# A change to a kernel

A Trainium2 kernel in raw Bass. Each change is traced through the code before it is run; then its result is given, and at the end why.

## The inputs

From the reference program:

~~~python
kernel_name = 'mk_adaln_d2_jaxref_r8_9cf02e'
~~~

The reference program's inputs, by name, type and shape:

~~~text
L0_attn_x: float32 [8, 256, 128]
L0_attn_wq: float32 [128, 8, 128]
L0_attn_wk: float32 [128, 8, 128]
L0_attn_wv: float32 [128, 8, 128]
L0_attn_wo: float32 [8, 128, 128]
L0_ffn_q_nw: float32 [255, 128]
L0_ffn_q_nb: float32 [255]
L0_ffn_q_w1: float32 [256, 128, 16]
L0_ffn_q_b1: float32 [256, 16]
L0_ffn_q_w2: float32 [256, 16, 128]
L0_ffn_q_b2: float32 [256, 128]
L0_ffn_k_nw: float32 [255, 128]
L0_ffn_k_nb: float32 [255]
L0_ffn_k_w1: float32 [256, 128, 16]
L0_ffn_k_b1: float32 [256, 16]
L0_ffn_k_w2: float32 [256, 16, 128]
L0_ffn_k_b2: float32 [256, 128]
L0_ffn_v_nw: float32 [255, 128]
L0_ffn_v_nb: float32 [255]
L0_ffn_v_w1: float32 [256, 128, 16]
L0_ffn_v_b1: float32 [256, 16]
L0_ffn_v_w2: float32 [256, 16, 128]
L0_ffn_v_b2: float32 [256, 128]
L0_ffn_f_nw: float32 [255, 128]
L0_ffn_f_nb: float32 [255]
L0_ffn_f_w1: float32 [256, 128, 16]
L0_ffn_f_b1: float32 [256, 16]
L0_ffn_f_w2: float32 [256, 16, 128]
L0_ffn_f_b2: float32 [256, 128]
L0_c: float32 [8, 128]
L0_wmod: float32 [128, 768]
L1_attn_W_in: float32 [128, 512]
L1_attn_conv_w: float32 [256, 4]
L1_attn_conv_b: float32 [256]
L1_attn_W_x: float32 [256, 96]
L1_attn_W_dt: float32 [64, 256]
L1_attn_b_dt: float32 [256]
L1_attn_A_log: float32 [256, 16]
L1_attn_D: float32 [256]
L1_attn_W_out: float32 [256, 128]
L1_ffn_Wqkv: float32 [6, 128, 3072]
L1_ffn_q_scale: float32 [6, 64]
L1_ffn_k_scale: float32 [6, 64]
L1_ffn_Wo: float32 [6, 1024, 128]
L1_ffn_ln_g: float32 [6, 128]
L1_ffn_ln_b: float32 [6, 128]
L1_ffn_W1: float32 [6, 128, 682]
L1_ffn_b1: float32 [6, 682]
L1_ffn_W2: float32 [6, 341, 128]
L1_ffn_b2: float32 [6, 128]
L1_c: float32 [8, 128]
L1_wmod: float32 [128, 768]
~~~

## The kernel

This version passes the check below. Parts that the changes do not touch are left out, as marked.

~~~python
import itertools
import math
import numpy as np
import concourse.bass as bass
from concourse import mybir
from contextlib import ExitStack
F32 = mybir.dt.float32
BF16 = mybir.dt.bfloat16
ALU = mybir.AluOpType
ACT = mybir.ActivationFunctionType
AX = mybir.AxisListType
NB, T, D = 8, 256, 128
NT = T // 128
# ... lines 14 to 16 left out
DI, NS, DTR, KC = 256, 16, 64, 4
# ... lines 18 to 24 left out
    def __init__(self, sem, per, credit=0):
        self.sem, self.per, self.credit = sem, per, credit
    def at(self, it, k, lag=0):
        return it * self.per + (k + self.credit - lag)
class Banks:
    def __init__(self, nc, ctx):
        self.ps = ctx.enter_context(nc.psum_tensor("ps", [128, 8, 512], F32))
        self.filled = [ctx.enter_context(nc.semaphore(f"filled{b}")) for b in range(8)]
        self.drained = [ctx.enter_context(nc.semaphore(f"drained{b}")) for b in range(8)]
        self.base_filled, self.base_drained = [0] * 8, [0] * 8
class Jobs:
    def __init__(self, banks, plan, iterations):
        self.banks, self.iterations, self.at = banks, iterations, {}
# ... lines 38 to 43 left out
    def out(self, name):
        return self.banks.ps[:, self.at[name][0], :]
    def free(self, it, name):
        b, _, before = self.at[name]
        return self.banks.drained[b], it * self.nd[b] + (self.banks.base_drained[b] + before + 1)
    def filled(self, it, name):
        b, n, _ = self.at[name]
        return self.banks.filled[b], it * self.nf[b] + (self.banks.base_filled[b] + n)
    def taken(self, it, name):
        sem, n = self.free(it, name)
        return sem, n + 1
    def sem_filled(self, name):
        return self.banks.filled[self.at[name][0]]
    def sem_drained(self, name):
        return self.banks.drained[self.at[name][0]]
# ... lines 59 to 64 left out
        self.nc, self.ctx, self.dram = nc, ctx, dram
        self.banks = Banks(nc, ctx)
# ... lines 67 to 73 left out
    def sb(self, ctx, name, shape, dt=F32):
        return ctx.enter_context(self.nc.sbuf_tensor(name, shape, dt))
    def sem(self, name):
        return self.ctx.enter_context(self.nc.semaphore(name))
# ... lines 78 to 81 left out
def spread(ap, n, at=1):
# ... lines 83 to 87 left out
        sb = lambda *a: core.sb(ctx, *a)
        self.core = core
        self.c, self.s = sb("c", [128, 2, NB]), sb("s", [128, 2, NB])
        self.wmod, self.sign = sb("wmod", [128, 2, 6 * D]), sb("sign", [128, 2, NB])
        self.mod_in, self.x_in, self.filled, self.silu, self.mod_ready = (
            core.sem(n) for n in ("prep_mod_in", "prep_x_in", "prep_filled", "prep_silu", "prep_mod"))
        self.jobs = Jobs(core.banks, [("mod0", 0, 1), ("mod1", 1, 1)], 1)
# ... lines 95 to 105 left out
        core, nc = self.core, self.core.nc
# ... lines 107 to 121 left out
        nc, jobs = self.core.nc, self.jobs
# ... lines 123 to 131 left out
        nc, jobs, sign = self.core.nc, self.jobs, self.sign
# ... lines 133 to 150 left out
def attention0(core):
    nc, d = core.nc, core.dram
    with ExitStack() as ctx:
        sb = lambda *a: core.sb(ctx, *a)
# ... lines 155 to 168 left out
        S = lambda n, per, credit=0: Count(core.sem("l0a_" + n), per, credit)
# ... lines 170 to 184 left out
        jobs = Jobs(core.banks, plan, NB + 1)
        made = lambda k, b, i: b + (i + LAG[k]) // H0
        x = core.xT
        not_first = lambda b: not (type(b) is int and b == 0)
# ... lines 189 to 200 left out
        with nc.Block() as block:
# ... lines 202 to 436 left out
            def _(dve):
# ... lines 438 to 465 left out
                def by_sum(b, i):
                    if i % 2:
                        four_ago(dve, b, i)
                    dve.wait_ge(*jobs.filled(made("O", b, i), f"O{i}"))
# ... lines 470 to 475 left out
                    nc.vector.tensor_tensor(Ot[:, i % 4, :, :], o[:, :, 0:D], spread(rsum[:, i % 2, :], D, 2), ALU.mult)\
                        .then_inc(jobs.sem_drained(f"O{i}"), 1)
# ... lines 478 to 481 left out
                def body(it, front, mid):
# ... lines 483 to 486 left out
                    for s in range(H0):
# ... lines 488 to 490 left out
                        head(rotary, s, 3)
                        head(by_sum, s, 6)
                        if s == 7 and mid:
# ... lines 494 to 499 stand in the diff
NETS = ("q", "k", "v", "f")
NCHUNK = 32
CAP = 128
NSPARE = 16
NWIN = NCHUNK + NSPARE
NSLOT = NWIN * CAP
WG = NWIN // 4
NTOK = NB * T
# ... lines 508 to 515 stand in the diff
        sb = lambda *a: core.sb(ctx, *a)
# ... lines 517 to 548 stand in the diff
    with ExitStack() as ctx:
        sb = lambda *a: core.sb(ctx, *a)
        A, Bf, Cf = (sb(n, [128, NTOK]) for n in ("tokens1", "work_b", "work_c"))
        xtok = sb("xtok", [128, NTILE, D])
        bits = sb("bits", [128, NTILE, NCHUNK], BF16)
        pa, pb = (sb(n, [128, NTILE, NCHUNK // 2], BF16) for n in ("path_a", "path_b"))
        C = sb("chunk1", [128, NTILE, NCHUNK], BF16)
        vtok = sb("vtok", [128, NTILE, D])
        got = [Bf[:, :].rearrange("p (i e) -> p i e", e=D), Cf[:, :].rearrange("p (i e) -> p i e", e=D), vtok[:, :, :],
# ... lines 558 to 589 stand in the diff
        plan = []
        for j, n in enumerate(("mean", "var", "xmean", "xvar")):
            plan += [(f"{n}{g}", 4 * (j % 2) + g, 1) for g in range(NG4)]
# ... lines 593 to 602 stand in the diff
        for t in range(S1 + 4):
            plan += step_jobs(t, 0, S1)
        for u in range(NB + 4):
# ... lines 606 to 615 left out
            if u - 4 == NB - 1:
                plan.append(("L3", 7, 1))
        plan += route(3)[1:]
        for t in range(S1, S1 + WG + 4):
            plan += step_jobs(t, S1, S1 + WG)
# ... lines 621 to 627 stand in the diff
        net_of = lambda s: s // WG
        with nc.Block() as block:
            @block.sync
            def _(sp):
                sp.dma_start(kst[:, :], d["rank"]).then_inc(kl, 16)
                core.scan_weights.load(core, sp)
                def fetch(t):
                    n = net_of(t)
                    if t % WG == 0:
                        sp.wait_ge(scattered[n], 16 * NTILE)
                    if t >= NROWS:
                        sp.wait_ge(*filled(f"X{t - NROWS}"))
                    src = R.rows[n % 3][(t % WG) * 512:(t % WG + 1) * 512, :].rearrange("(w s) r -> s w r", s=128)
                    sp.dma_start(rows[:, t % NROWS, :, :], src).then_inc(win_in[t % NROWS], 16)
                def put(s):
# ... lines 643 to 665 stand in the diff
                        fetch(t)
# ... lines 667 to 676 stand in the diff
                            renew(m // WG + 2, part)
                for t in range(S1 + NROWS + 4):
                    step(t, 0, S1)
                for t in range(S1, S1 + WG + NROWS + 4):
                    step(t, S1, S1 + WG)
            @block.tensor
            def _(pe):
# ... lines 684 to 698 left out
                for g in range(NG4):
                    pe.wait_ge(xn_ready, g + 1)
                    pe.wait_ge(*free(f"XT{g}"))
                    for j in range(4):
# ... lines 703 to 708 stand in the diff
                        pe.wait_ge(*free(f"L{n}"))
                    for i in tiles:
                        last = nc.tensor.matmul(out(f"L{n}")[:, i * NCHUNK:(i + 1) * NCHUNK], A[:, tile(i)], R.top[:, n, :], start=True, stop=True)
# ... lines 712 to 721 left out
                def count(n):
                    pe.wait_ge(chunk_ready, n + 1)
# ... lines 724 to 732 left out
                def step(t, lo, hi):
                    def stage(lag):
# ... lines 735 to 790 stand in the diff
                    count(n)
                pe.wait_ge(node_ready, 1)
                for t in range(S1 + 4):
                    step(t, 0, S1)
                for u in range(NB + 4):
                    if u < NB:
                        b = u
                        if b == 0:
                            for n in range(2):
                                pe.wait_ge(fetched[n], 16 * NTILE)
# ... lines 801 to 822 left out
                    if 0 <= b < NB:
                        if b == 0:
                            pe.wait_ge(fetched[2], 16 * NTILE)
# ... lines 826 to 842 left out
                pe.wait_ge(fetched[3], 16 * NTILE)
# ... lines 844 to 849 left out
            def _(act):
# ... lines 851 to 884 left out
                act.sem_inc(xt_ready, 1)
                def step(t, lo, hi):
# ... lines 887 to 911 stand in the diff
                    act.wait_ge(win_out[j], 16 * (S1 // NOUTS))
                for u in range(NB + 5):
                    if u < NB:
                        act.wait_ge(*filled(f"QK{u}"))
                        nc.scalar.activation(xw[:, u % 2, :], out(f"QK{u}"), ACT.Copy).then_inc(sem_drained(f"QK{u}"), 1)
# ... lines 917 to 928 left out
                    if 0 <= b < NB:
                        act.wait_ge(*filled(f"PT{b}"))
                        nc.scalar.activation(ow[:, b % 2, :], out(f"PT{b}"), ACT.Copy).then_inc(sem_drained(f"PT{b}"), 1)
# ... lines 932 to 934 left out
                    if 0 <= b < NB:
                        if b == 0:
                            act.wait_ge(scattered[2], 16 * NTILE)
# ... lines 938 to 947 left out
            def _(pool):
# ... lines 949 to 952 left out
                def scatter(n, pause):
                    pool.wait_ge(slot_ready, n + 1)
                    if n == 0:
                        pool.wait_ge(R.zeroed, 48)
# ... lines 957 to 959 left out
                    for i in range(NTILE):
                        nc.gpsimd.indirect_dma_start(R.rows[n % 3][:, :], bass.IndirectOffsetOnAxis(ap=slot[:, n, i:i + 1], axis=0),
                                                     xtok[:, i, :], None).then_inc(scattered[n], 16)
                        if pause and i % 2 == 1:
                            pool.wait_ge(scattered[n], 16 * (i + 1))
                def gather(n, pause):
                    for j in range(NOUTS):
                        pool.wait_ge(win_out[j], 16 * (WG // NOUTS) * (n + 1))
# ... lines 968 to 981 left out
            def _(dve):
# ... lines 983 to 1019 left out
                def walk(n):
                    dve.wait_ge(*filled(f"L{n}"))
                    nc.vector.tensor_tensor(bits[:, :, :], out(f"L{n}").rearrange("p (i m) -> p i m", m=NCHUNK),
                                            spread(R.top_b[:, n, :], NTILE), ALU.is_gt).then_inc(sem_drained(f"L{n}"), 1)
# ... lines 1024 to 1038 left out
                    dve.sem_inc(chunk_ready, 1)
                def place(n):
# ... lines 1041 to 1061 left out
                    nc.vector.tensor_tensor(t1[:, :, :], ranked(f"RF{n}"), t1[:, :, :], ALU.add).then_inc(sem_drained(f"RF{n}"), 1)
# ... lines 1063 to 1069 left out
                    dve.sem_inc(slot_ready, 1)
                def spare_tables(n):
                    nc.vector.tensor_tensor(t1[:, :, :], spread(spares_to[:, :], NSPARE), spread(spare_no, NCHUNK, 2), ALU.is_le)
                    dve.drain()
                    nc.vector.tensor_reduce(cid[:, :], t1[:, :, :], axis=AX.X, op=ALU.add)
# ... lines 1075 to 1096 stand in the diff
                        n, g = net_of(s), s % WG
# ... lines 1098 to 1113 stand in the diff
                    spare_tables(n)
                for t in range(S1 + 4):
                    step(t, 0, S1)
# ... lines 1117 to 1153 left out
class ScanWeights:
    def __init__(self, core, ctx):
        sb = lambda *a: core.sb(ctx, *a)
# ... lines 1157 to 1162 left out
        self.loads = core.sem("l1a_loads")
    def load(self, core, sp):
        d = core.dram
        for dst, n in ((self.win[:, :], "win"), (self.wx[:, :, :], "wx"), (self.wdt[:, :], "wdt"), (self.wout[:, :, :], "wout"),
                       (self.taps[:, :, :].rearrange("p k c -> p (k c)"), "convw"), (self.cb[:, :], "convb"), (self.bdt[:, :], "bdt"),
                       (self.A[:, :, :], "A_log"), (self.Dp[:, :], "Dp"), (self.sel[:, :], "sel")):
            sp.dma_start(dst, d[n]).then_inc(self.loads, 16)
# ... lines 1170 to 1174 left out
        core.nc.scalar.activation(rates, rates, ACT.Copy, scale=-1.0)
# ... lines 1176 to 1184 left out
        sb = lambda *a: core.sb(ctx, *a)
        self.core = core
        self.wqk, self.wv, self.wo = sb("wqk", [128, 2 * H1 * E1]), sb("wv1", [128, H1 * E1]), sb("wo1", [128, H1 // 2, D])
        self.w1, self.w2, self.par = sb("w1", [128, 2 * FI]), sb("w2", [128, len(FCH), D]), sb("par", [128, 3 + 2 * len(FCH)])
# ... lines 1189 to 1191 left out
        self.loads = core.sem("l1f_loads")
# ... lines 1193 to 1224 left out
def mamba1(core):
    nc, d = core.nc, core.dram
    NG = NS // 2
    with ExitStack() as ctx:
        sb = lambda *a: core.sb(ctx, *a)
        G = core.scan_weights
        win, wx, wdt, wout, wtap, cb, bdt, A, Dp, sel_b = G.win, G.wx, G.wdt, G.wout, G.taps, G.cb, G.bdt, G.A, G.Dp, G.sel_b
        parts2 = sb("parts", [96, 2, T], BF16)
# ... lines 1233 to 1240 left out
        S = lambda n, per, credit=0: Count(core.sem("l1a_" + n), per, credit)
# ... lines 1242 to 1252 left out
        jobs = Jobs(core.banks, [(n, b, 1) for _, n, b in order], NB + 1)
        part_of = {n: p for p, n, _ in order}
        rest, lrs = jobs.out("XD")[DTR:96, T:2 * T], jobs.out("var")[:, T:2 * T]
# ... lines 1256 to 1267 left out
        with nc.Block() as block:
# ... lines 1269 to 1272 left out
            def _(pool):
# ... lines 1274 to 1280 left out
                def read_out(b, g):
                    s = g % 2
                    four = lambda t: t[:, s, :, :, :].rearrange("p k j l -> p k (j l)")
# ... lines 1284 to 1355 left out
                def out(it, b):
                    pe.wait_ge(yy_ready.sem, yy_ready.at(b, 1))
                    pe.wait_ge(*jobs.free(it, "OUT"))
                    for k in range(2):
                        last = nc.tensor.matmul(jobs.out("OUT")[:, 0:T], wout[:, k, :], yy[:, k, :], start=(k == 0), stop=(k == 1))
                    last.then_inc(jobs.sem_filled("OUT"), 1)
# ... lines 1362 to 1406 left out
            def _(act):
# ... lines 1408 to 1465 left out
                def body(it, y, front, mid):
                    b = it - 1
                    xs, sres, parts = xs2[:, y, :, :], sres2[:, y, :, :], parts2[:, y, :]
# ... lines 1469 to 1522 left out
            def _(dve):
# ... lines 1524 to 1540 left out
                def steps(it, dt):
# ... lines 1542 to 1570 left out
                def body(it, y, front, mid):
                    b = it - 1
                    xs, dt, du, parts = xs2[:, y, :, :], dt2[:, y, :, :], du2[:, y, :, :], parts2[:, y, :]
# ... lines 1574 to 1624 left out
def local1(core, store_to):
    nc, d = core.nc, core.dram
    N = L1 * NB
    FC = len(FCH)
    with ExitStack() as ctx:
        sb = lambda *a: core.sb(ctx, *a)
        own = core.local
        wqk, wv, wo, w1, w2, par, Y = own.wqk, own.wv, own.wo, own.w1, own.w2, own.par, own.Y
        scales, rot, wmask, loads = own.scales, own.rot, own.wmask, own.loads
        seen, halves = own.seen, own.halves
        tab = sb("tab", [128, L1, 4, NT, E1])
# ... lines 1636 to 1654 left out
        gl, hid = sb("gl3", [128, FC, T]), sb("hid3", [128, FC, T])
        S = lambda n, per, credit=0: Count(core.sem("l1f_" + n), per, credit)
# ... lines 1657 to 1668 left out
        front_ok, values_ok, mid_ok, late_ok = (core.sem(f"l1f_{n}_weights") for n in ("front", "values", "mid", "late"))
# ... lines 1670 to 1688 left out
        jobs = Jobs(core.banks, [(n, b, 1) for _, n, b in order], N + 2)
        heads_view = lambda ap: ap.rearrange("p (h e) -> p h e", e=EH)
        pairs_view = lambda ap: ap.rearrange("p (a b) -> p a b", b=128)
        not_first = lambda step: not (type(step) is int and step == 0)
# ... lines 1693 to 1700 left out
        with nc.Block() as block:
# ... lines 1702 to 1750 left out
            def _(pe):
# ... lines 1752 to 1772 left out
                def scores(it, t):
# ... lines 1774 to 1783 left out
                    for i in range(H1):
                        j, m = i % 2, i // 2
                        p, n = 64 * j, f"S{t}.{j}"
                        for w in range(4):
                            even, odd = blocks_of(t, w)
                            last = nc.tensor.matmul(jobs.out(n)[w * W:(w + 1) * W, m * 64:(m + 1) * 64],
                                                    qT[p:p + 64, t, m, w * W:(w + 1) * W],
                                                    kT[p:p + 64, even:odd + 1:odd - even, m, :], start=False, stop=(m == H1 // 2 - 1),
                                                    tile_position=(p, w * W))
# ... lines 1793 to 1799 left out
                def turn_weights(it, m, t):
                    pe.wait_ge(weights_ready.sem, weights_ready.at(m, t + 1))
                    for j in range(2):
                        n = f"P{t}.{j}"
                        pe.wait_ge(*jobs.free(it, n))
                        for i in range(4):
                            pair = z[:, t, 8 * j + 2 * i:8 * j + 2 * i + 2, :].rearrange("p s k -> p (s k)")
# ... lines 1807 to 1867 left out
                def normalise():
                    bank = lambda b: core.banks.ps[:, b, :]
# ... lines 1870 to 1874 left out
                def body(it, front, mid, late):
                    m, n = it - 1, it - 2
                    begin = not not_first(it)
                    pair = lambda a: (a + ".0", a + ".1")
# ... lines 1879 to 1923 left out
            def _(act):
# ... lines 1925 to 2005 left out
                def normalise():
                    bank = lambda b: core.banks.ps[:, b, :]
# ... lines 2008 to 2127 left out
            def _(dve):
# ... lines 2129 to 2140 left out
                def center_rest():
                    bank = lambda b: core.banks.ps[:, b, :]
# ... lines 2143 to 2277 left out
        core = Core(nc, ctx, dram)
        core.scan_weights = ScanWeights(core, ctx)
# ... lines 2280 to 2283 left out
        core.local = LocalSetup(core, ctx)
        mamba1(core)
        local1(core, out)
def layouts(v):
# ... lines 2288 to 2290 left out
        a[f"c{i}"] = v[f"L{i}_c"].T
        a[f"wmod{i}"] = v[f"L{i}_wmod"]
    for n in ("wq", "wk"):
# ... lines 2294 to 2300 stand in the diff
    for n in "qkvf":
        w = lambda p: v[f"L0_ffn_{n}_{p}"]
        top_w.append(np.pad(w("nw")[0:NCHUNK - 1].T, ((0, 0), (0, 1))))
        top_b.append(np.broadcast_to(np.pad(w("nb")[0:NCHUNK - 1], (0, 1))[None, :], (128, NCHUNK)))
        nodes = np.zeros((NCHUNK, D, 4, 8), np.float32)
        nodes[chunks, :, chunks % 4, 0:7] = w("nw")[below].transpose(0, 2, 1)
        bound = np.full((4, 8, NCHUNK), -1.0, np.float32)
        bound[chunks % 4, 0:7, chunks] = w("nb")[below]
        bound[chunks % 4, 7, chunks] = 1.0
        bound = np.tile(bound.reshape(32, NCHUNK), (4, 1))
# ... lines 2311 to 2322 stand in the diff
    a["win"], a["wdt"] = m("W_in"), m("W_dt")
    a["wx"], a["wout"], a["A_log"] = two(m("W_x")), two(m("W_out")), two(m("A_log"))
    a["convw"] = np.broadcast_to(m("conv_w").T.reshape(1, KC * DI), (128, KC * DI))
# ... lines 2326 to 2342 left out
def constants():
# ... lines 2344 to 2354 left out
    agree = np.zeros((8, 8), f)
    agree[0, leaf] = 2.0 * b5 - 1
    agree[1 + b5, leaf] = 2.0 * b6 - 1
    agree[3 + 2 * b5 + b6, leaf] = 2.0 * b7 - 1
    agree[7, leaf] = 1.0 - b5 - b6 - b7
# ... lines 2360 to 2366 stand in the diff
    inv_freq = (f(1) / f(10000) ** (pairs / f(E1))).astype(f)
    t = np.arange(T, dtype=f)
    freqs = np.tile(t[:, None] * inv_freq[None, :], 2)
# ... lines 2370 to 2380 left out
def kernel(**inputs):
# ... lines 2382 to 2384 left out
    arrays, dram = {}, {}
    for name, value in {**layouts(inputs), **constants()}.items():
        value = np.ascontiguousarray(value)
        arrays[f"in_{name}"] = value
        dram[name] = nc.dram_tensor(f"in_{name}", value.shape, mybir.dt.from_np(value.dtype), kind="ExternalInput").ap()
# ... lines 2390 to 2393 left out
~~~

## The check

Each version is built for the chip and then run in the instruction-level simulator with its race detector on. The run must end, and the outputs must be finite and agree with the reference within bounds. A version can fail by a data race, a semaphore race, a deadlock, NaN or inf, wrong values, a read of memory that it has not written, or a refusal by the build. The simulator fills memory that was never written with NaN and refuses most reads of bytes that still belong to an earlier tile.

## Change 1, to the kernel above

~~~diff
--- before.py
+++ after.py
@@ -494,6 +494,8 @@
                             add_out(it, it - 1)
                         if s == 0 and front:
                             center(it)
+                        if s >= 4 and not not_first(it):
+                            core.routed.split_piece(nc, dve, s - 4)
                 every_iteration(dve, body)
                 dve.drain()
         jobs.close()
@@ -508,8 +510,8 @@
 NTILE = NTOK // 128
 WROW = 256 + 32
 NROWS, NOUTS = 4, 4
-SPARES = (0, 5, 10, 14, 19, 24, 28, 32, 32, 32, 32, 32, 32)
-RENEW = ((7, 4), (8, 5), (9, 6), (10, 7), (11, 0), (13, 1), (15, 2), (17, 3))
+NPART, NROW = 3, 96
+RENEW = tuple((WG - 1 + g, g) for g in range(8))
 class Routed:
     def __init__(self, core, ctx):
         nc = core.nc
@@ -517,32 +519,52 @@
         self.top, self.top_b = sb("top_w", [128, 4, NCHUNK]), sb("top_b", [128, 4, NCHUNK])
         self.thr = sb("node_thr", [128, 4, NCHUNK + 8])
         self.w = [sb(f"leaves_{i}", [128, NCHUNK, WROW]) for i in range(2)]
-        self.tab = [sb(f"leaftab_{i}", [128, NCHUNK // 4, 2 * 128]) for i in range(2)]
+        self.tabs = sb("leaf_parts", [NROW, 4, NCHUNK // 4, 2 * 128], BF16)
+        wide = self.w[1][:, :, :].rearrange("p c k -> p (c k)")
+        self.whole = wide[:, 0:2048]
+        self.parts = wide[:, 2048:2048 + NPART * 1024].bitcast(BF16).rearrange("p (q m) -> p q m", q=NPART)
         self.zero = sb("zero_row", [128, D])
         self.rows = [nc.dram_tensor(f"rows_{n}", (NSLOT, D), F32, kind="Internal").ap() for n in NETS[:3]]
         self.outs = [nc.dram_tensor(f"outs_{n}", (NSLOT, D), F32, kind="Internal").ap() for n in NETS[:3]]
         self.loads, self.zeroed, self.zero_set = core.sem("routed_loads"), core.sem("routed_zeroed"), core.sem("routed_zero_set")
         self.again = [core.sem(f"routed_again{i}") for i in range(2)]
-        self.total = 16 * (3 + 4)
+        self.whole_in, self.split, self.moved = core.sem("routed_whole_in"), core.sem("routed_split"), core.sem("routed_moved")
+        self.total = 16 * (3 + 2)
     def set_of(self, n):
         return n % 2
     def load_set(self, core, sp, n, sem):
         s = self.set_of(n)
         sp.dma_start(self.w[s][:, :, :], core.dram[f"{NETS[n]}_w"].rearrange("(c p) k -> p c k", p=128)).then_inc(sem, 16)
-        sp.dma_start(self.tab[s][:, :, :], core.dram[f"{NETS[n]}_tabp"].rearrange("p (g k) -> p g k", k=256)).then_inc(sem, 16)
     def load_group(self, core, sp, n, g):
         s = self.set_of(n)
         sp.dma_start(self.w[s][:, 4 * g:4 * g + 4, :],
                      core.dram[f"{NETS[n]}_w"][512 * g:512 * g + 512, :].rearrange("(c p) k -> p c k", p=128)).then_inc(self.again[s], 16)
-        sp.dma_start(self.tab[s][:, g, :], core.dram[f"{NETS[n]}_tabp"][:, 256 * g:256 * g + 256]).then_inc(self.again[s], 16)
+    def split_piece(self, nc, dve, i):
+        c = slice(512 * i, 512 * i + 512)
+        rest, (high, mid, low) = self.whole[:, c], (self.parts[:, q, c] for q in range(NPART))
+        dve.wait_ge(self.whole_in, 16)
+        nc.vector.tensor_copy(high, rest)
+        dve.drain()
+        nc.vector.tensor_tensor(rest, rest, high, ALU.subtract)
+        dve.drain()
+        nc.vector.tensor_copy(mid, rest)
+        dve.drain()
+        nc.vector.tensor_tensor(low, rest, mid, ALU.subtract).then_inc(self.split, 1)
     def load(self, core, sp):
+        sp.dma_start(self.whole, core.dram["tabs"]).then_inc(self.whole_in, 16)
         for t, n in ((self.top, "top_w"), (self.top_b, "top_b"), (self.thr, "thr")):
             sp.dma_start(t[:, :, :], core.dram[n].rearrange("p (n c) -> p n c", n=4)).then_inc(self.loads, 16)
-        for n in range(2):
-            self.load_set(core, sp, n, self.loads)
+        self.load_set(core, sp, 0, self.loads)
         sp.wait_ge(self.zero_set, 1)
         for i in range(3):
             sp.dma_start(self.rows[i].rearrange("(p w) r -> p w r", p=128), spread(self.zero[:, :], NWIN)).then_inc(self.zeroed, 16)
+        sp.wait_ge(self.split, 4)
+        for n in range(4):
+            for q in range(NPART):
+                sp.dma_start(self.tabs[32 * q:32 * q + 32, n, :, :].rearrange("p g k -> p (g k)"), self.parts[32 * n:32 * n + 32, q, :])\
+                    .then_inc(self.moved, 16)
+        sp.wait_ge(self.moved, 16 * 4 * NPART)
+        self.load_set(core, sp, 1, self.loads)
 def routed0(core):
     nc, d, R = core.nc, core.dram, core.routed
     U32 = mybir.dt.uint32
@@ -558,32 +580,36 @@
                Bf[:, :].rearrange("p (i e) -> p i e", e=D)]
         rows = sb("win_rows", [128, NROWS, 4, D])
         xw, hid = sb("win_x", [128, 4, 512]), sb("win_hid", [128, 2, 512])
-        ow, oh = sb("win_out", [128, NOUTS, 512]), sb("win_leaf", [128, 3, 512])
+        ow, oh = sb("win_out", [128, NOUTS, 512]), sb("win_leaf", [NROW, 3, 512], BF16)
         node = sb("win_node", [128, 2, 512], BF16)
-        kst = sb("rank_consts", [128, 4 * NCHUNK + 2 * NSPARE + 4 + 2 * 128])
+        kst = sb("rank_consts", [128, 4 * NCHUNK + 2 * NSPARE + 4 + 128 + NROW])
         first, ones_c, chunk_no = (kst[:, i * NCHUNK:(i + 1) * NCHUNK] for i in range(3))
         fours = kst[:, 3 * NCHUNK:3 * NCHUNK + 7]
         k0 = 4 * NCHUNK
         limits, spare_no = kst[:, k0:k0 + NSPARE - 1], kst[:, k0 + NSPARE:k0 + 2 * NSPARE]
         k0 += 2 * NSPARE
-        quarter, earlier, agree = kst[:, k0:k0 + 4], kst[:, k0 + 4:k0 + 132], kst[:, k0 + 132:k0 + 260]
-        earlier_b, ones_b, mean_b, agree_b = (sb(n, [128, 128], BF16) for n in ("earlier_b", "ones_b", "mean_b", "agree_b"))
+        quarter, earlier, agree = kst[:, k0:k0 + 4], kst[:, k0 + 4:k0 + 132], kst[:, k0 + 132:k0 + 132 + NROW]
+        earlier_b, ones_b, mean_b = (sb(n, [128, 128], BF16) for n in ("earlier_b", "ones_b", "mean_b"))
+        agree_b = sb("agree_b", [128, NROW], BF16)
         first_b = sb("first_b", [128, NTILE, NCHUNK], BF16)
-        t1, t2 = (sb(n, [128, NTILE, NCHUNK]) for n in ("rank_t1", "rank_t2"))
+        t1, t2 = sb("rank_t1", [128, NTILE, NCHUNK]), R.zero[:, 0:7 * NSPARE].rearrange("p (k j) -> p k j", j=7)
         place1 = sb("place", [128, NTILE])
         spares, spares_to, delta = (sb(n, [128, NCHUNK]) for n in ("spares", "spares_to", "delta"))
         cid, four, tix, pick = sb("cid", [128, NSPARE]), sb("four", [128, NSPARE]), sb("tix", [128, 4]), sb("pick", [128, 4, 4])
         spare_thr = sb("spare_thr", [128, 4, 4])
         slot = sb("slot", [128, 4, NTILE], U32)
-        wrow, trow = (sb(n, [128, 4, NSPARE], U32) for n in ("spare_w_row", "spare_tab_row"))
+        chunk_of, group_of = (sb(n, [128, 4, NSPARE], U32) for n in ("spare_chunk", "spare_group"))
+        fronts = sb("spare_front", [128, 13, 160])
+        front = [fronts[:, w, :] for w in range(13)] + [t1[:, :, :].rearrange("p i c -> p (i c)")[:, 160 * w:160 * w + 160] for w in range(3)]
+        last_w = [Cf[:, :].rearrange("p (w e) -> p w e", e=D)] * 2 + [xtok[:, :, :], Cf[:, :].rearrange("p (w e) -> p w e", e=D)]
+        spare_tab = vtok[0:NROW, :, :].rearrange("p i e -> p (i e)").bitcast(BF16).rearrange("p (w k) -> p w k", k=2 * 128)
         mx, sm, rsm = (sb(n, [128, 2, NT]) for n in ("mx1", "sm1", "rsm1"))
         sem = lambda n: core.sem("l0f_" + n)
         kl, consts, node_ready = sem("consts_loaded"), sem("consts"), sem("leaf_preset")
         centered, squared, scaled, h_ready, xn_ready, xt_ready = (sem(n) for n in ("centered", "squared", "scaled", "h", "xn", "xt"))
-        chunk_ready, slot_ready, spare_ready = sem("chunks"), sem("slots"), sem("spares")
-        scattered, fetched, spare_in = [sem(f"scattered{n}") for n in range(4)], [sem(f"fetched{n}") for n in range(4)], [sem(f"spares_in{g}") for g in range(4)]
+        chunk_ready, slot_ready = sem("chunks"), sem("slots")
+        scattered, fetched, staged = [sem(f"scattered{n}") for n in range(4)], [sem(f"fetched{n}") for n in range(4)], sem("spares_staged")
         win_in, win_out = [sem(f"win_in{j}") for j in range(NROWS)], [sem(f"win_out{j}") for j in range(NOUTS)]
-        x_ready, node_bits, oh_ready, hid_ready, out_ready = (sem(n) for n in ("win_turned", "win_nodes", "win_leaves", "win_hid", "win_evicted"))
         qk_ready, mx_ready, e_ready, P_ready, PT_ready, y_ready, yt_ready = (sem(n) for n in ("qk", "mx", "e", "P", "PT", "y", "yt"))
         NG4 = NTOK // 512
         S1 = 3 * WG
@@ -593,10 +619,10 @@
         plan += [(f"XT{g}", g, 1) for g in range(NG4)]
         route = lambda n: [(f"L{n}", 0, 1), (f"TOT{n}", 3, 1), (f"RK{n}", 1, 1), (f"RF{n}", 2, 1)]
         def step_jobs(t, lo, hi):
-            a = [(f"X{t}", 4, 1)] if t < hi else []
-            for name, lag, banks in (("N", 1, (5,)), ("OH", 2, (3,)), ("H", 3, (6, 1)), ("O", 4, (7, 2))):
+            a = []
+            for name, lag, banks in (("X", 0, (4, 0)), ("N", 1, (5,)), ("OH", 2, (3,)), ("H", 3, (6, 1)), ("O", 4, (7, 2))):
                 if lo <= t - lag < hi:
-                    a += [(f"{name}{t - lag}" + (f".{j}" if len(banks) > 1 else ""), bank, 1) for j, bank in enumerate(banks)]
+                    a.append((f"{name}{t - lag}", banks[(t - lag) % len(banks)], 1))
             return a
         for n in range(3):
             plan += route(n)
@@ -621,7 +647,7 @@
         plan += [(f"FT{g}", g, 1) for g in range(NG4)]
         jobs = Jobs(core.banks, plan, 1)
         x = core.xT
-        out, filled, free = jobs.out, (lambda n: jobs.filled(0, n)), (lambda n: jobs.free(0, n))
+        out, filled, free, taken = jobs.out, (lambda n: jobs.filled(0, n)), (lambda n: jobs.free(0, n)), (lambda n: jobs.taken(0, n))
         sem_filled, sem_drained = jobs.sem_filled, jobs.sem_drained
         c512 = lambda g: slice(g * 512, (g + 1) * 512)
         tile = lambda i: slice(i * 128, (i + 1) * 128)
@@ -643,23 +669,12 @@
                     n = net_of(s)
                     if s == S1:
                         sp.wait_ge(fetched[0], 16 * NTILE)
-                    sp.wait_ge(out_ready, s + 1)
+                    sp.wait_ge(*taken(f"O{s}"))
                     dst = R.outs[n % 3][(s % WG) * 512:(s % WG + 1) * 512, :].rearrange("(w s) e -> s w e", s=128)
                     sp.dma_start(dst, ow[:, s % NOUTS, :].rearrange("p (w e) -> p w e", e=D)).then_inc(win_out[s % NOUTS], 16)
-                def spare(n, i):
-                    g, w, s = i // 8, i % 4, R.set_of(n)
-                    if i == 0:
-                        sp.wait_ge(spare_ready, n + 1)
-                    if i % 8 == 0:
-                        sp.wait_ge(*filled(f"O{n * WG + g}.1"))
-                    if i % 8 < 4:
-                        row = sp.value_load(wrow[0:1, n, 4 * g + w:4 * g + w + 1])
-                        sp.dma_start(R.w[s][:, 4 * g + w, :], d[f"{NETS[n]}_w"][bass.ds(row, 128), :]).then_inc(spare_in[g], 16)
-                    else:
-                        row = sp.value_load(trow[0:1, n, 4 * g + w:4 * g + w + 1])
-                        sp.dma_start(R.tab[s][32 * w:32 * w + 32, g, :], d[f"{NETS[n]}_tabr"][bass.ds(row, 32), :]).then_inc(spare_in[g], 16)
                 def renew(n, g):
-                    sp.wait_ge(*filled(f"O{(n - 2) * WG + (g if 4 <= g else 8 + g)}.1"))
+                    sp.wait_ge(staged, 4 * (n - 1))
+                    sp.wait_ge(*filled(f"O{(n - 2) * WG + g}"))
                     R.load_group(core, sp, n, g)
                 def step(t, lo, hi):
                     if t < hi:
@@ -667,10 +682,6 @@
                     s = t - NROWS - 4
                     if lo <= s < hi:
                         put(s)
-                    n, g = net_of(s), s % WG
-                    if lo <= s < hi and SPARES[g] < SPARES[g + 1]:
-                        for i in range(SPARES[g], SPARES[g + 1]):
-                            spare(n, i)
                     for after, part in RENEW:
                         m = s - after
                         if m % WG == 0 and m // WG in (0, 1):
@@ -703,6 +714,7 @@
                         last = nc.tensor.transpose(out(f"XT{g}")[:, tile(j)], A[:, tile(4 * g + j)], core.ident[:, :])
                     last.then_inc(sem_filled(f"XT{g}"), 1)
                 pe.wait_ge(R.loads, R.total)
+                pe.wait_ge(R.moved, 16 * 4 * NPART)
                 pe.wait_ge(consts, 1)
                 def logits(n, tiles, last_tile):
                     if tiles[0] == 0:
@@ -735,56 +747,59 @@
                         s = t - lag
                         if lo <= s < hi:
                             n, g = net_of(s), s % WG
-                            at = g if g < 8 else g - 8
-                            yield s, n, g, at, R.w[R.set_of(n)], R.tab[R.set_of(n)]
-                    for s, n, g, at, wt, tab in stage(0):
+                            yield s, n, g
+                    def first_of(n, g, w):
+                        return R.w[R.set_of(n)][:, 4 * g + w, 0:160] if g < 8 else front[4 * (g - 8) + w]
+                    def last_of(n, g, w):
+                        return R.w[R.set_of(n)][:, 4 * g + w, 160:WROW] if g < 8 else last_w[n][:, 4 * (g - 8) + w, :]
+                    def table_of(n, g, w):
+                        return R.tabs[:, n, g, :] if g < 8 else spare_tab[:, 4 * (g - 8) + w, :]
+                    for s, n, g in stage(0):
                         pe.wait_ge(win_in[s % NROWS], 16 * (s // NROWS + 1))
                         pe.wait_ge(*free(f"X{s}"))
                         for w in range(4):
                             last = nc.tensor.transpose(out(f"X{s}")[:, tile(w)], rows[:, s % NROWS, w, :], core.ident[:, :])
                         last.then_inc(sem_filled(f"X{s}"), 1)
-                    for s, n, g, at, wt, tab in stage(1):
+                    for s, n, g in stage(1):
                         if g == 0 and n >= 2:
-                            pe.wait_ge(R.again[R.set_of(n)], 16 * 2 * 8)
+                            pe.wait_ge(R.again[R.set_of(n)], 16 * 8)
                         if g >= 8:
-                            pe.wait_ge(spare_in[g - 8], 16 * 8 * (n + 1))
-                        pe.wait_ge(x_ready, s + 1)
+                            pe.wait_ge(staged, 4 * n + g - 7)
+                        pe.wait_ge(*taken(f"X{s}"))
                         pe.wait_ge(*free(f"N{s}"))
                         for w in range(4):
-                            last = nc.tensor.matmul(out(f"N{s}")[32 * w:32 * w + 32, tile(w)], wt[:, 4 * at + w, 256:WROW],
+                            last = nc.tensor.matmul(out(f"N{s}")[32 * w:32 * w + 32, tile(w)], first_of(n, g, w)[:, 128:160],
                                                     xw[:, s % 4, tile(w)], start=True, stop=True, tile_position=(0, 32 * w))
                         last.then_inc(sem_filled(f"N{s}"), 1)
-                    for s, n, g, at, wt, tab in stage(2):
-                        pe.wait_ge(node_bits, s + 1)
+                    for s, n, g in stage(2):
+                        pe.wait_ge(*taken(f"N{s}"))
                         pe.wait_ge(*free(f"OH{s}"))
-                        nc.tensor.matmul(out(f"OH{s}"), agree_b[:, :], node[:, s % 2, :], start=True, stop=True).then_inc(sem_filled(f"OH{s}"), 1)
-                    for s, n, g, at, wt, tab in stage(3):
-                        pe.wait_ge(oh_ready, s + 1)
-                        for j in range(2):
-                            pe.wait_ge(*free(f"H{s}.{j}"))
-                        for j in range(2):
-                            q = slice(64 * j, 64 * j + 64)
-                            nc.tensor.matmul(out(f"H{s}.{j}")[:, 0:T], tab[q, at, 0:128], oh[q, s % 3, j * T:(j + 1) * T],
-                                             start=True, stop=False, tile_position=(64 * j, 0))
+                        nc.tensor.matmul(out(f"OH{s}")[0:NROW, :], agree_b[:, :], node[:, s % 2, :], start=True, stop=True)\
+                            .then_inc(sem_filled(f"OH{s}"), 1)
+                    for s, n, g in stage(3):
+                        pe.wait_ge(*taken(f"OH{s}"))
+                        pe.wait_ge(*free(f"H{s}"))
+                        if g < 8:
+                            nc.tensor.matmul(out(f"H{s}"), table_of(n, g, 0)[:, 0:128], oh[:, s % 3, :],
+                                             start=True, stop=False, skip_group_check=True)
+                        else:
+                            for w in range(4):
+                                nc.tensor.matmul(out(f"H{s}")[:, tile(w)], table_of(n, g, w)[:, 0:128], oh[:, s % 3, tile(w)],
+                                                 start=(w == 0), stop=False, skip_group_check=True)
                         for w in range(4):
-                            last = nc.tensor.matmul(out(f"H{s}.{w // 2}")[:, tile(w % 2)], wt[:, 4 * at + w, 0:128], xw[:, s % 4, tile(w)],
-                                                    start=False, stop=(w % 2 == 1))
-                            if w % 2:
-                                last.then_inc(sem_filled(f"H{s}.{w // 2}"), 1)
-                    for s, n, g, at, wt, tab in stage(4):
-                        pe.wait_ge(hid_ready, s + 1)
-                        for j in range(2):
-                            pe.wait_ge(*free(f"O{s}.{j}"))
-                        for pair in ((0, 2), (1, 3)):
-                            for w in pair:
-                                q = slice(64 * (w // 2), 64 * (w // 2) + 64)
-                                nc.tensor.matmul(out(f"O{s}.{w // 2}")[:, tile(w % 2)], oh[q, s % 3, tile(w)], tab[q, at, 128:256],
-                                                 start=True, stop=False, tile_position=(64 * (w // 2), 0))
-                            for w in pair:
-                                last = nc.tensor.matmul(out(f"O{s}.{w // 2}")[:, tile(w % 2)], hid[:, s % 2, tile(w)],
-                                                        wt[:, 4 * at + w, 128:256], start=False, stop=True)
-                                if w % 2:
-                                    last.then_inc(sem_filled(f"O{s}.{w // 2}"), 1)
+                            last = nc.tensor.matmul(out(f"H{s}")[:, tile(w)], first_of(n, g, w)[:, 0:128], xw[:, s % 4, tile(w)],
+                                                    start=False, stop=(w == 3), skip_group_check=True)
+                        last.then_inc(sem_filled(f"H{s}"), 1)
+                    for s, n, g in stage(4):
+                        pe.wait_ge(*taken(f"H{s}"))
+                        pe.wait_ge(*free(f"O{s}"))
+                        for w in range(4):
+                            nc.tensor.matmul(out(f"O{s}")[:, tile(w)], oh[:, s % 3, tile(w)], table_of(n, g, w)[:, 128:256],
+                                             start=(w == 0), stop=False, skip_group_check=True)
+                        for w in range(4):
+                            last = nc.tensor.matmul(out(f"O{s}")[:, tile(w)], hid[:, s % 2, tile(w)], last_of(n, g, w),
+                                                    start=False, stop=(w == 3), skip_group_check=True)
+                        last.then_inc(sem_filled(f"O{s}"), 1)
                 every = list(range(NTILE))
                 for n in range(3):
                     logits(n, every, NTILE - 1)
@@ -887,25 +902,16 @@
                     if t < hi:
                         act.wait_ge(*filled(f"X{t}"))
                         nc.scalar.activation(xw[:, t % 4, :], out(f"X{t}"), ACT.Copy).then_inc(sem_drained(f"X{t}"), 1)
-                        act.drain()
-                        act.sem_inc(x_ready, 1)
                     s = t - 3
                     if lo <= s < hi:
-                        for j in range(2):
-                            act.wait_ge(*filled(f"H{s}.{j}"))
-                            nc.scalar.activation(hid[:, s % 2, j * T:(j + 1) * T], out(f"H{s}.{j}")[:, 0:T],
-                                                 ACT.Relu if net_of(s) < 3 else ACT.Gelu).then_inc(sem_drained(f"H{s}.{j}"), 1)
-                        act.drain()
-                        act.sem_inc(hid_ready, 1)
+                        act.wait_ge(*filled(f"H{s}"))
+                        nc.scalar.activation(hid[:, s % 2, :], out(f"H{s}"), ACT.Relu if net_of(s) < 3 else ACT.Gelu)\
+                            .then_inc(sem_drained(f"H{s}"), 1)
                     s = t - 4
                     if lo <= s < hi:
                         act.wait_ge(win_out[s % NOUTS], 16 * (s // NOUTS))
-                        for j in range(2):
-                            act.wait_ge(*filled(f"O{s}.{j}"))
-                            nc.scalar.activation(ow[:, s % NOUTS, j * T:(j + 1) * T], out(f"O{s}.{j}")[:, 0:T], ACT.Copy)\
-                                .then_inc(sem_drained(f"O{s}.{j}"), 1)
-                        act.drain()
-                        act.sem_inc(out_ready, 1)
+                        act.wait_ge(*filled(f"O{s}"))
+                        nc.scalar.activation(ow[:, s % NOUTS, :], out(f"O{s}"), ACT.Copy).then_inc(sem_drained(f"O{s}"), 1)
                 for t in range(S1 + 4):
                     step(t, 0, S1)
                 for j in range(NOUTS):
@@ -1075,22 +1081,40 @@
                     dve.drain()
                     nc.vector.tensor_scalar(cid[:, :], cid[:, :], float(NCHUNK - 1), None, ALU.min)
                     dve.drain()
-                    nc.vector.tensor_scalar(wrow[:, n, :], cid[:, :], 128.0, None, ALU.mult)
-                    steps = t2[:, :, 0:7]
+                    nc.vector.tensor_copy(chunk_of[:, n, :], cid[:, :])
+                    if n == 0:
+                        dve.wait_ge(R.zeroed, 48)
+                    steps = t2
                     nc.vector.tensor_tensor(steps, spread(cid[:, :], 7, 2), spread(fours, NSPARE), ALU.is_ge)
                     nc.vector.tensor_tensor(pick[:, :, :], cid[:, :].rearrange("p (g w) -> p g w", w=4), spread(quarter, 4), ALU.mult)
                     dve.drain()
                     nc.vector.tensor_reduce(four[:, :], steps, axis=AX.X, op=ALU.add)
                     nc.vector.tensor_reduce(tix[:, :], pick[:, :, :], axis=AX.X, op=ALU.add)
                     dve.drain()
-                    nc.vector.tensor_scalar(trow[:, n, :], four[:, :], 32.0, None, ALU.mult)
+                    nc.vector.tensor_copy(group_of[:, n, :], four[:, :])
                     nc.vector.tensor_tensor(t1[:, 0:4, :], spread(tix[:, :], NCHUNK, 2), spread(chunk_no, 4), ALU.is_equal)
                     dve.drain()
                     nc.vector.tensor_tensor(t1[:, 0:4, :], t1[:, 0:4, :], spread(R.thr[:, n, 0:NCHUNK], 4), ALU.mult)
                     dve.drain()
                     nc.vector.tensor_reduce(spare_thr[:, n, :], t1[:, 0:4, :], axis=AX.X, op=ALU.add)
                     dve.drain()
-                    dve.sem_inc(spare_ready, 1)
+                def stage(n, w):
+                    if w == 0:
+                        if n >= 2:
+                            dve.wait_ge(R.again[R.set_of(n)], 16 * 8)
+                        if n == 2:
+                            for i in range(3):
+                                dve.wait_ge(scattered[i], 16 * NTILE)
+                    if w % 4 == 0 and n > 0:
+                        dve.wait_ge(*filled(f"O{n * WG - 4 + w // 4}"))
+                    chunk = dve.value_load(chunk_of[0:1, n, w:w + 1], min_val=0, max_val=NCHUNK - 1)
+                    group = dve.value_load(group_of[0:1, n, w:w + 1], min_val=0, max_val=NCHUNK // 4 - 1)
+                    own = R.w[R.set_of(n)][:, bass.ds(chunk, 1), :].rearrange("p c k -> p (c k)")
+                    nc.vector.tensor_copy(front[w], own[:, 0:160])
+                    nc.vector.tensor_copy(last_w[n][:, w, :], own[:, 160:WROW])
+                    done = nc.vector.tensor_copy(spare_tab[:, w, :], R.tabs[:, n, bass.ds(group, 1), :].rearrange("p g k -> p (g k)"))
+                    if w % 4 == 3:
+                        done.then_inc(staged, 1)
                 def step(t, lo, hi):
                     s = t - 1
                     if lo <= s < hi:
@@ -1098,16 +1122,16 @@
                         thr = R.thr[:, n, NCHUNK + g:NCHUNK + g + 1] if g < 8 else spare_thr[:, n, g - 8:g - 7]
                         dve.wait_ge(*filled(f"N{s}"))
                         nc.vector.tensor_scalar(node[:, s % 2, :], out(f"N{s}"), thr, None, ALU.is_gt).then_inc(sem_drained(f"N{s}"), 1)
-                        dve.drain()
-                        dve.sem_inc(node_bits, 1)
                     s = t - 2
                     if lo <= s < hi:
                         if s >= 3:
-                            dve.wait_ge(*filled(f"O{s - 3}.1"))
+                            dve.wait_ge(*filled(f"O{s - 3}"))
                         dve.wait_ge(*filled(f"OH{s}"))
-                        nc.vector.tensor_scalar(oh[:, s % 3, :], out(f"OH{s}"), 0.0, None, ALU.max).then_inc(sem_drained(f"OH{s}"), 1)
-                        dve.drain()
-                        dve.sem_inc(oh_ready, 1)
+                        nc.vector.tensor_scalar(oh[:, s % 3, :], out(f"OH{s}")[0:NROW, :], 0.0, None, ALU.max).then_inc(sem_drained(f"OH{s}"), 1)
+                    s = t - 1
+                    if lo <= s < hi and s % WG < 8:
+                        for w in (2 * (s % WG), 2 * (s % WG) + 1):
+                            stage(net_of(s), w)
                 for n in range(3):
                     walk(n)
                     place(n)
@@ -2294,7 +2318,7 @@
         a[n] = v["L0_attn_" + n].reshape(D, H0 * D)
     a["wvT"] = v["L0_attn_wv"].transpose(2, 1, 0).reshape(D, H0 * D)
     a["wo0"] = v["L0_attn_wo"].transpose(1, 0, 2).reshape(D, H0 * D)
-    top_w, top_b, thr = [], [], []
+    top_w, top_b, thr, tabs = [], [], [], []
     chunks = np.arange(NCHUNK)
     below = np.stack([NCHUNK - 1 + chunks] + [2 * NCHUNK - 1 + 2 * chunks + i for i in range(2)]
                      + [4 * NCHUNK - 1 + 4 * chunks + i for i in range(4)], axis=1)
@@ -2311,12 +2335,12 @@
         own = np.stack([bound[np.arange(128), 4 * g + np.arange(128) // 32] for g in range(8)], axis=1)
         thr.append(np.concatenate([bound, own], axis=1))
         w1 = w("w1").reshape(NCHUNK, 8, D, LW).transpose(0, 2, 1, 3).reshape(NCHUNK, D, 128)
-        a[n + "_w"] = np.concatenate([w1, w("w2").reshape(NCHUNK, 128, D), nodes.reshape(NCHUNK, D, 32)], axis=2).reshape(NCHUNK * 128, WROW)
+        a[n + "_w"] = np.concatenate([w1, nodes.reshape(NCHUNK, D, 32), w("w2").reshape(NCHUNK, 128, D)], axis=2).reshape(NCHUNK * 128, WROW)
         bias = np.full((NCHUNK, 8, 8, LW), -BIG, np.float32)
         bias[:, np.arange(8), np.arange(8), :] = w("b1").reshape(NCHUNK, 8, LW)
         tab = np.concatenate([bias.reshape(NLEAF, 128), w("b2")], axis=1)
-        a[n + "_tabr"] = tab
-        a[n + "_tabp"] = np.tile(tab.reshape(NCHUNK // 4, 32, 256).transpose(1, 0, 2).reshape(32, NCHUNK // 4 * 256), (4, 1))
+        tabs.append(tab.reshape(NCHUNK // 4, 32, 256).transpose(1, 0, 2).reshape(32, NCHUNK // 4 * 256))
+    a["tabs"] = np.concatenate(tabs, axis=0)
     a["top_w"], a["top_b"], a["thr"] = (np.concatenate(m, axis=1) for m in (top_w, top_b, thr))
     two = lambda w: w.reshape(2, 128, -1).transpose(1, 0, 2)
     m = lambda p: v["L1_attn_" + p]
@@ -2360,7 +2384,8 @@
     a["rank"] = np.concatenate([
         every(CAP * np.arange(NCHUNK)), every(np.ones(NCHUNK)), every(np.arange(NCHUNK)), every(np.pad(4.0 * np.arange(1, 8), (0, NCHUNK - 7))),
         every(CAP * np.arange(1, NSPARE + 1)), every(np.arange(NSPARE)),
-        (k[:, None] // 32 == np.arange(4)[None, :]).astype(f), (k[:, None] < k[None, :]).astype(f), np.kron(np.eye(16, dtype=f), agree)], axis=1)
+        (k[:, None] // 32 == np.arange(4)[None, :]).astype(f), (k[:, None] < k[None, :]).astype(f),
+        np.tile(np.kron(np.eye(4, dtype=f), agree), (4, NPART))], axis=1)
     a["tri"] = (k[:, None] <= k[None, :]).astype(f)
     a["sel"] = (np.arange(96)[:, None] % (2 * NS) == np.arange(2 * NS)[None, :]).astype(f)
     pairs = np.arange(0, E1, 2, dtype=f)
~~~

### Trace

1. Diff order.
- attention0 DVE body: `split_piece` for s = 4..7, first iteration only.
- Constants: `SPARES` removed; `NPART, NROW = 3, 96`; `RENEW` becomes (11+g, g).
- `Routed`: the two fp32 `tab` buffers become the bf16 `tabs` [96,4,8,256]. `whole` and `parts` are views of `w[1]`. New semaphores are `routed_whole_in`, `routed_split` and `routed_moved`; total is 80.
- `routed0` buffers: `oh` bf16 on 96 rows, smaller `kst` and `agree_b`, `t2` inside `R.zero`, `fronts`, `last_w` in Cf/xtok, `spare_tab` in vtok, `staged`.
- Plan: X banks (4,0), H (6,1), O (7,2), each alternating; N 5, OH 3.
- SP: `put` waits on `taken`, the spare DMAs are gone, `renew` waits on `staged`.
- PE: new operands, one bank per H and O job.
- ACT and DVE: drains and separate increments removed, `stage(n, w)` added.
- Host: rows reordered as w1, nodes, w2; `tabs`; `agree` tiled to 96 columns.

2. Split. `not not_first(it)` holds only for the Python int 0, so s = 4..7 gives pieces 0..3, 4 × 512 = 2048 columns, and `split` reaches 4. `whole` is columns 0..2047 of 9216; `parts` is 3072 fp32 words = 3 × 2048 bf16. Each dependent step has a `dve.drain()` before it, and `low` carries the increment. SP waits for 4, then 12 DMAs give `moved` = 192, which SP awaits before `load_set(..., 1, ...)` overwrites the views. PE waits for both 80 and 192. Does the new SP wait block something DVE needs before s = 4? The call site of `load` is left out; nothing printed shows it ahead of the attention inputs.

3. Table layout. Net n occupies rows 32n..32n+31 of `whole`; each part q goes to rows 32q..32q+31 of `tabs`. `agree` is a 32×32 block tiled (4,3), so OH has 96 rows with the same selection repeated three times. High + mid + low restores close to fp32 in the fp32 accumulator. The sign of `thr` (-1 default, +1 in row 7) fits the `is_gt` only if the omitted setup negates it; that part is unchanged.

4. Off-diagonal blocks of N. Matmuls write only `[32w:32w+32, tile(w)]`, while `agree_b` now sums all four row blocks. Old code read 64-row halves, so a zero was required only inside a pair. Is the whole bank preset? `node_ready` is named `leaf_preset` and its writes are omitted. DVE has always read all of `out(f"N{s}")`, so all of it was written, but the printed lines do not show the preset value. No printed line gives a different value to other pairs. Step start flags clear bits, not data, as the Trainium skill's PSUM page says, so a preset persists.

5. Shapes. N uses `first_of[...][:, 128:160]`, the nodes in the new row order; H uses 0:128; O uses 160:288 = 128 columns. `kst` width 128+32+4+128+96 equals the host concatenation 4·32+16+16+4+128+96. H with g < 8: one K=96 matmul starts all 512 columns, then four fp32 matmuls add. H with g ≥ 8 and O: `start=(w == 0)` clears the bank's bits once, the other three table matmuls find clear bits and overwrite, and the second four add. All write 128 partitions and 512 fp32, one bank.

6. Plan against PE order. Step 5 issues X5 bank 0, N4 bank 5, OH3 bank 3, H2 bank 6, O1 bank 2; the plan appends the same order. X1 in bank 0 follows L2, whose drain `free` awaits. Steps 36..39 issue no X, and the plan also stops at `t - lag < hi`. `taken` is `free` plus one, exactly this job's drain since each has one drain.

7. Removed waits. `x_ready`, `node_bits`, `oh_ready`, `hid_ready` and `out_ready` are replaced by the increment on the writing instruction, which fires on completion. Slots: xw[t%4] was last read by H(t-4) at PE step t-1, before X(t). node[s%2] was read by OH(s-2) at PE step s, before N(s) at s+1. hid[s%2] was read by O(s-2) at step s+2, before H(s) at s+3. oh[s%3] awaits `filled(O{s-3})`. ow awaits `win_out`. All hold.

8. Stage, net 0. DVE step 1 stages w = 0,1 after N0, so PE's load waits are inherited. By g = 7 all 16 are staged, `staged` = 4. PE at g = 8 needs 4n+1 = 1, at g = 11 needs 4. `chunk_of` and `group_of` are written before drains in `spare_tables`. Only each fourth w's table copy increments. Are the earlier copies covered? PE's read follows a completion increment on the last copy, so the earlier copies have finished.

9. Stage, nets 1 to 3. Net 1, w = 0 at DVE step 13 waits for O8, which PE issues at step 12 from inputs of earlier DVE steps; w = 12 waits for O11. O is the last reader of table and last weights, and PE issues it after H, the last reader of front. Net 2 at step 25 waits for `again[0]` = 128. SP renews groups 0..7 at t = 19..26; t = 26 needs X22 and taken O18, both reachable with PE at step 25. `renew(2, g)` waits for `staged` 4 and O(g); `renew(3, g)` at t = 31..38 waits for 8 and O(12+g). No cycle. Net 3 waits for O32..O35 and `again[1]`.

10. Borrowed memory. Cf serves nets 0 and 1; `got[1]` is Cf, and `gather(1)` waits for all 24 window stores, after O23. Net 2 uses xtok, after all three `scattered` waits. vtok receives `got[2]` only after net 2's windows. For net 3 Cf and vtok hold k and v already used by attention, which precedes N36 on PE. `front[13..15]` use 480 of 512 columns of `t1`; nets 0..2 finish `spare_tables` before any stage, and net 3's waits behind `walk(3)`. `R.zero` is overwritten only after `zeroed` 48. Any further use of `t2` lies in omitted lines.

11. Build. Net SBUF change in routed0: -16384 +16384 for tables, -2048 `t2`, -3072 `oh`, -64 `agree_b`, -128 `kst`, +8320 fronts = +3008 bytes. The total cannot be formed. Six fewer semaphores. DVE performs 128 `value_load`s, as SP did before. Dynamic reads step within partitions, with dim 0 the partition, and bounds 31 and 7 match the dims. The bf16 writes go to SBUF, and no PSUM operand is narrow.

12. Weighing. No printed line yields a certain fault. Residual risks are the place of `load` in SP's stream (deadlock), the preset of N's far off-diagonal blocks (wrong values), and 3 KiB of SBUF. The riskiest new access is `stage` overwriting `front`, `last_w` and `spare_tab`; `dve.wait_ge(*filled(f"O{n * WG - 4 + w // 4}"))` closes it. The forecast is a pass.

Verdict before the run: it passes the check (chance of passing: 75 in 100).

### Result

The version failed with a data race.

~~~text
RaceCondition: Single-core race (core 0)
READ(leaves_1) without proper synchronization with prior op WRITE(leaves_1) that updates routed_again1 to 176, but this READ only waited on routed_again1 >= 144. The prior op is SDMA packets on HWDGE queue of SP (qSPDynamicHW) engines 0,1,2,3,4,5,6,7,8,9,10,11,12,13,14,15 (#141 on engine 0).
Prior Instruction I-1807 :  SP DMACopy wait:S[filled2]>=52 out=[dt.float32@leaves_1_set+8064:[[9216, 128], [288, 4], [1, 288]]] in=[dt.float32@in_f_w_set+1032192:[[288, 128], [36864, 4], [1, 288]]] queue=qSPDynamicHW mode=Copy oob_is_err=True cce_op=AluOpType.bypass single_packet=False ant_dge_precooked=True  update:S[routed_again1]+=16
Current Instruction I-7685 : DVE TensorCopy out=[dt.float32@spare_front_set:[[2080, 128], [1, 160]]] in=[dt.float32@leaves_1_set:R[DVE_tmp_7690][[9216, 128], [1, 160]]] 
~~~

## Trying a fix

The READ is `stage(3, 0)` copying `front[0]` from `leaves_1` on DVE; the WRITE is SP's renewal of net f, group 7 (8064 = 28 * 288). Eight renewals bring `again[1]` to 128, yet the WRITE's update reaches 176, eleven increments. `RENEW` now places net 3's groups 5, 6, 7 at s = 28, 29, 30. SP's first loop reaches them at t = 36, 37, 38, and the second loop begins at t = 36, so `renew(3, 5)` to `renew(3, 7)` run again. The new `RENEW` line triples what was one repeat, (17, 3) at s = 29; the READ's 144 covers none of group 7's second copy. Each renewal need be issued only once. Guarding the shared condition by `lo <= s < hi`, as `put` is, cures this; a larger wait would keep redundant overwrites.

~~~diff
--- before.py
+++ after.py
@@ -685,5 +685,5 @@
                     for after, part in RENEW:
                         m = s - after
-                        if m % WG == 0 and m // WG in (0, 1):
+                        if lo <= s < hi and m % WG == 0 and m // WG in (0, 1):
                             renew(m // WG + 2, part)
                 for t in range(S1 + NROWS + 4):
~~~

All sixteen renewals have s = 11..18 or 23..30, inside the first loop's 0..35, and the second loop accepts only s from 36, which matches none. Each `again` semaphore then ends at exactly 128, so the waits in `stage` and on PE cover every write. No memory or semaphore is added, and no wait loses a needed increment. What the stopped run may have hidden is net 3's reuse of `Cf`, `vtok` and `t1`, and wrong values; the same accesses of nets 0 to 2 were not reported, so a pass is likelier. Chance of passing: 82 in 100.

The patched version passed the check.

The pass confirms that issuing each renewal once removes the reported race and that net 3's reuse of `Cf`, `vtok` and `t1` hid no fault that the check sees. The patched version was not run on a chip. The patch cures the fault for the check and gives up only the three repeated copies. A wait for 176 before net 3's staging is another place by the code, untried, and would keep them.

## Why change 1 failed

A compute engine's read must be ordered after an SP DMA's earlier write of its bytes, by a wait that covers the write's update or by a chain of other waits; the message applies this even to identical bytes. Before the change PE alone read group 3, at N39, after X40, whose fetch SP issues after that group's repeat. The repeats rewrite the same bytes from the same source, and the first copies precede net 3's staging by far, so a chip likely reads correct values (not run). By the Trainium skill's DMA page an engine's semaphore write lands only after that engine's earlier writes, and both DMAs here span 128 partitions and so all 16 engines. The full count of X40's fetch therefore covered the repeat of group 3. `stage(3, 0)` follows N36, which PE issues after X37; X37's fetch comes after the repeat of group 5 alone, which agrees with the message's 144 and leaves groups 6 and 7 uncovered.

On a chip. Only the checker objects to this; by the code and the pages no harm to the result on a chip follows (not run).

The trace in hindsight. Step 9 went wrong. It placed "`renew(3, g)` at t = 31..38" and treated each renewal as issued once, counting the first loop only. The printed ranges of the two SP loops overlap at t = 36..43, and the renewal condition has no `lo <= s < hi`, unlike the `put` above it. Evaluating it at the overlap and setting the total of increments beside step 9's own net 3 stage would have exposed the write that no wait covers. Step 12 then named the `filled(O...)` wait as closing the riskiest access; that wait protects the staged destinations, not the source `R.w[1]` that `stage` newly reads. The residual risks it listed, load order, the preset and 3 KiB of SBUF, were not what failed, and the patched version passed with all three unchanged.

To carry over. When a schedule table changes and its driver runs in two loops with overlapping ranges, evaluate each unguarded trigger in both loops and compare the total semaphore increments with every wait, above all for a newly added reader of the refilled buffer. A write whose increment a wait does not count must be ordered with the reader by some other chain.
